# A change to a kernel

A Trainium2 kernel in raw Bass. Each change is traced through the code before it is run; then its result is given, and at the end why.

## The inputs

From the reference program:

~~~python
kernel_name = 'mk_conv_preact_d2_conv_nhwc768_r2_3e757d'
~~~

The reference program's inputs, by name, type and shape:

~~~text
x: float32 [4, 32, 32, 384]
L0_conv_in_proj_w: float32 [384, 384]
L0_conv_conv_w: float32 [192, 1, 3, 3]
L0_conv_conv_b: float32 [192]
L0_conv_x_proj_w: float32 [4, 56, 192]
L0_conv_dt_projs_w: float32 [4, 192, 24]
L0_conv_dt_projs_b: float32 [4, 192]
L0_conv_A_logs: float32 [768, 16]
L0_conv_Ds: float32 [768]
L0_conv_out_norm_g: float32 [192]
L0_conv_out_norm_b: float32 [192]
L0_conv_out_proj_w: float32 [384, 192]
L1_conv_router_w: float32 [4, 384]
L1_conv_router_b: float32 [4]
L1_conv_fc1_w: float32 [4, 96, 384]
L1_conv_fc1_b: float32 [4, 96]
L1_conv_fc2_w: float32 [4, 384, 96]
L1_conv_fc2_b: float32 [4, 384]
~~~

## The kernel

This version passes the check below. Parts that the changes do not touch are left out, as marked.

~~~python
from contextlib import ExitStack
import concourse.bass as bass
from concourse import mybir
F32 = mybir.dt.float32
BF16 = mybir.dt.bfloat16
ALU = mybir.AluOpType
ACT = mybir.ActivationFunctionType
AX_X = mybir.AxisListType.X
P = 128
BATCH = 4
HW = 32
L = HW * HW
# ... lines 13 to 15 left out
DI = 192
HALF = DI - P
# ... lines 18 to 37 left out
BLK = 8
# ... lines 39 to 43 left out
CARRIES = {(2, 11): 0, (2, 12): 1, (2, 14): 2, (2, 15): 3, (3, 8): 4, (3, 11): 5}
ROUND_AT = (7, 10, 13)
ROUNDS = 3
AHEAD = 2
LN2 = 0.693147
LOG_MAX = 80.0
Y_STORED = 16 * 3
LAST_U = UNITS - 1
KINDS = (2, 0, 1)
XD = ((0, 2, 1, 3), (0, 1, 2, 3))
def need(eng, semaphore, value):
    if isinstance(value, int) and value <= 0:
        return
    eng.wait_ge(semaphore, value)
def neighbours(chunk):
    assert C // GN_GROUPS <= P
    return [c for c in range(NC) if abs(c - chunk) <= 1]
def halves():
    return [slice(q * BANK, (q + 1) * BANK) for q in range(L // BANK)]
def unit_of(u):
    return u // 4, u // 2 % 2, u % 2
def chunks_of(u):
    order = [("Z", ch) for ch in range(4)] + [("BT", 0)]
    if u % 2 == 0:
        order += [("UT", ch) for ch in range(4)]
    return order + [("DUP", i) for i in range(4)]
CHUNK = {}
for _u in range(UNITS):
    for _what in chunks_of(_u):
        CHUNK[(_u, *_what)] = len(CHUNK)
def chunk_slot(what, i):
    return {"Z": (0, 1, 2, 3), "BT": (4,), "UT": (5, 7, 10, 13), "DUP": (16, 17, 18, 19)}[what][i]
def u_load(b, what):
    return 3 * b + ("flat", "turned", "skip").index(what)
def by_block(t):
    return t.rearrange("p (j k) -> p k j", k=BLK)
def turned_from(t):
    return t.rearrange("p (j k w) -> p k w j", k=BLK, w=HW)
def turned_to(t):
    return t.rearrange("p (k w j) -> p k w j", k=BLK, w=HW)
def load_rows(sp, d, keep, shared, u):
    b, o, s = unit_of(u)
    rows = keep["rows"]
    sp.dma_start(rows[0:R], d["xd"][b, o, s * PR:s * PR + R]).then_inc(shared["rows_in"], 16)
    sp.dma_start(rows[PR:PR + N], d["xd"][b, o, 2 * PR + s * N:2 * PR + (s + 1) * N]).then_inc(shared["rows_in"], 16)
def load_u(sp, d, keep, shared, b, what):
    part = slice(b % 2 * HALF, (b % 2 + 1) * HALF)
    src = d["u"][b // 2] if what == "skip" else d["ub"][b // 2, ("flat", "turned").index(what)]
    sp.dma_start(keep["u01"][:], src[b % 2]).then_inc(shared["u_in"], 16)
    for lh in range(2):
        dst, rest = keep["u2"][lh * HALF:(lh + 1) * HALF], src[2, part]
        if what == "skip":
            sp.dma_start(dst, rest[:, halves()[lh]]).then_inc(shared["u_in"], 16)
        else:
            sp.dma_start(dst.rearrange("c (k j) -> c k j", k=BLK),
                         rest.rearrange("c (k r j) -> c k r j", k=BLK, r=2)[:, :, lh]).then_inc(shared["u_in"], 16)
def round_cols(r):
    return slice(r * BANK, (r + 1) * BANK)
def tokens(t, blk):
    return t[:, blk * P:(blk + 1) * P]
class Units:
    def __init__(self, nc, ctx, keep, ys, shared):
        def sb(name, shape, dt=F32):
            return ctx.enter_context(nc.sbuf_tensor("m_" + name, shape, dt))
        def sem(name):
            return ctx.enter_context(nc.semaphore("m_" + name))
        self.nc, self.keep, self.shared = nc, keep, shared
        flat = {k: ys[k][:].rearrange("p a l -> p (a l)") for k in ("y0", "y1")}
        self.zs, self.ez = flat["y0"][:, 0:ROUNDS * BANK], flat["y0"][:, ROUNDS * BANK:]
        self.dt_of = self.zs.rearrange("p (k c) -> p k c", k=BLK)
        self.lnz = flat["y1"][:, 0:ROUNDS * BANK]
        self.dup = (ys["y1"], sb("dup", [P, CG, L]))
        self.wz = flat["y1"][:, ROUNDS * BANK:]
        self.ut = sb("ut", [P, BLK, DI])
        self.dtut = sb("dtut", [P, 2, BLK, DI])
        self.bt = sb("bt", [P, 2, N, BLK])
        self.amin = sb("amin", [P, UNITS // BATCH * STEPS])
        self.aneg = sb("aneg", [P, UNITS // BATCH * STEPS])
        self.dsum = sb("dsum", [P, 2])
        self.dd = keep["area"][:].rearrange("p a l -> p (a l)").rearrange("p (n k j) -> p n k j", n=N, k=BLK)
# ... lines 124 to 129 stand in the diff
        self.dsum_ready = sem("dsum_ready")
        self.abs_ready = sem("abs_ready")
        self.exp_ready = sem("exp_ready")
        self.w_ready = sem("w_ready")
        self.ln_ready = sem("ln_ready")
        self.short_ready = sem("short_ready")
        self.log_ready = sem("log_ready")
        self.floor_ready = sem("floor_ready")
        self.dt_ready = sem("dt_ready")
        self.dtu_ready = sem("dtu_ready")
        self.d_even = sem("d_even")
        self.d_odd = sem("d_odd")
        self.b_row = sem("b_row")
        self.dup_in = [sem(f"dup_in{g}") for g in range(CG)]
    def build_d(self, eng, tt, u, piece):
        eng.wait_ge(self.chunk_taken, CHUNK[u, "BT", 0] + 1)
        need(eng, self.b_row, STEPS * (u - 1) + 6 * (piece + 1) if u else 0)
        rows_n = slice(4 * piece, 4 * piece + 4)
        shape = [P, 4 * BLK, HALF]
        tt(self.dd[:, rows_n].rearrange("p n k j -> p (n k) j"),
           self.bt[:, u % 2, rows_n].rearrange("p n k -> p (n k)").unsqueeze(2).broadcast_to(shape),
           self.keep["mask"][:].unsqueeze(1).broadcast_to(shape), ALU.mult).then_inc(self.d_odd if piece % 2 else self.d_even, 1)
    def double(self, sp, u, groups):
        for g in groups:
            sp.wait_ge(self.chunk_taken, CHUNK[u, "DUP", 1 if g < 2 else 3] + 1)
            have = slice(HALF, P) if g == 1 else slice(0, HALF)
            lack = slice(0, HALF) if g == 1 else slice(HALF, P)
            sp.dma_start(self.dup[u % 2][lack, g], self.dup[u % 2][have, g]).then_inc(self.dup_in[g], 16)
    def chunk(self, pe, u, what, i):
        b, o, s = unit_of(u)
        pm, rows, u01, u2, eye = self.pm, self.keep["rows"], self.keep["u01"], self.keep["u2"], self.keep["eye"]
        need(pe, self.chunk_taken, CHUNK[u, what, i])
        if what == "Z":
            pe.wait_ge(self.shared["rows_in"], 16 * 2 * (u + 1))
            for x in range(2):
                mm = pe.matmul(pm[:, x * DI:(x + 1) * DI], tokens(rows[0:R + 1], 2 * i + x), self.keep["wdt"][:, o + 2 * s],
                               start=True, stop=True)
        if what == "BT":
            for blk in range(BLK):
                mm = pe.transpose(pm[:, blk * N:(blk + 1) * N], tokens(rows[PR:PR + N], blk), eye[PR:PR + N, PR:PR + N])
        if what == "UT":
# ... lines 171 to 183 stand in the diff
            here = slice(r * HALF, (r + 1) * HALF)
            for blk in range(BLK):
                mm = pe.transpose(pm[0:chans.stop - chans.start, blk::BLK], self.dt_of[here, blk, chans], eye[here, here])
        mm.then_inc(self.chunk_done, 1)
    def take_chunk(self, act, u, what, i):
        nc, pm = self.nc, self.pm
        act.wait_ge(self.chunk_done, CHUNK[u, what, i] + 1)
        if what == "Z":
            need(act, self.dtu_ready, u)
            need(act, self.dt_ready, ROUNDS * u)
            dst, src = self.zs[:, 2 * DI * i:2 * DI * (i + 1)], pm[:, 0:2 * DI]
        if what == "BT":
            need(act, self.d_even, 2 * (u - 1))
            need(act, self.d_odd, 2 * (u - 1))
            dst = self.bt[:, u % 2].rearrange("p n k -> p k n")
            src = pm[:, 0:BLK * N].rearrange("p (k n) -> p k n", k=BLK)
        if what == "UT":
            need(act, self.dtu_ready, u)
            dst, src = self.ut[:, 2 * i:2 * i + 2], pm[:, 0:2 * DI].rearrange("p (x c) -> p x c", x=2)
        if what == "DUP":
            cols = halves()[i % 2]
            if i < 2:
                nc.scalar.copy(self.dup[u % 2][HALF:P, 1, cols], pm[HALF:P])
            dst, src = self.dup[u % 2][0:HALF, 0 if i < 2 else 2, cols], pm[0:HALF]
        if what == "Z" and u:
            nc.scalar.copy(dst, src)
            nc.scalar.activation(self.ez[:, 2 * DI * i:2 * DI * (i + 1)], src, ACT.Abs).then_inc(self.chunk_taken, 1)
        else:
            nc.scalar.copy(dst, src).then_inc(self.chunk_taken, 1)
    def exponent(self, act, u, part):
        nc, zs, ez = self.nc, self.zs, self.ez
        if part == 0:
            act.wait_ge(self.chunk_taken, CHUNK[u, "Z", 3] + 1)
            nc.scalar.activation(ez, zs, ACT.Abs).then_inc(self.abs_ready, 1)
        if part == 1:
            if u:
                act.wait_ge(self.chunk_taken, CHUNK[u, "Z", 3] + 1)
            else:
                act.wait_ge(self.abs_ready, 1)
            nc.scalar.activation(ez, ez, ACT.Exp, scale=-1.0).then_inc(self.exp_ready, 1)
        if part == 2:
            act.wait_ge(self.exp_ready, u + 1)
            nc.scalar.activation(self.wz, ez, ACT.Identity, bias=1.0).then_inc(self.w_ready, 1)
    def build_rows(self, act, u, piece, lo, hi):
        if lo == 0:
            act.wait_ge(self.chunk_taken, CHUNK[u, "BT", 0] + 1)
            need(act, self.b_row, STEPS * (u - 1) + 6 * (piece + 1) if u else 0)
        for at in range(lo, min(hi, 4 * BLK)):
            n, blk = 4 * piece + at // BLK, at % BLK
            row = self.nc.scalar.activation(self.dd[:, n, blk], self.keep["mask"][:], ACT.Identity,
                                            scale=self.bt[:, u % 2, n, blk:blk + 1])
        if hi >= 4 * BLK:
            row.then_inc(self.d_even, 1)
    def times_u(self, dve, u):
        dve.wait_ge(self.dt_ready, ROUNDS * (u + 1))
        dve.wait_ge(self.chunk_taken, CHUNK[u - u % 2, "UT", 3] + 1)
        need(dve, self.b_row, STEPS * (u - 1))
        self.nc.vector.tensor_tensor(self.dtut[:, u % 2].rearrange("p k c -> p (k c)"), self.zs, self.ut[:].rearrange("p k c -> p (k c)"),
                                     ALU.mult).then_inc(self.dtu_ready, 1)
class Norm:
    def __init__(self, nc, ctx, keep, ys):
        def sb(name, shape):
            return ctx.enter_context(nc.sbuf_tensor("n_" + name, shape, F32))
        def sem(name):
            return ctx.enter_context(nc.semaphore("n_" + name))
        self.nc, self.keep, self.ys = nc, keep, ys
        self.yt, self.sz = (ys[k][:].rearrange("p a l -> p (a l)").rearrange("p (t b c) -> p t b c", b=2, c=DI) for k in ("y1", "y0"))
        self.rest = keep["u01"][:].rearrange("p (t c) -> p t c", c=P)
        self.st = sb("st", [P, TT, 2, 6])
        self.mv = sb("mv", [P, TT, 2, 2])
        self.scale = sb("scale", [P, TT, 2])
        self.shift = sb("shift", [P, TT, 2])
        self.eps = sb("eps", [P, 1])
        self.y_in, self.sz_in = sem("y_in"), sem("sz_in")
        self.yt_done = sem("yt_done")
        self.yt_taken = sem("yt_taken")
        self.eps_ready = sem("eps_ready")
        self.stat_ready = sem("stat_ready")
        self.std_ready = sem("std_ready")
        self.shift_ready = sem("shift_ready")
# ... lines 264 to 271 left out
    def turn(self, pe, ps, t):
        for kind in range(KIND):
            mm = pe.transpose(ps[:, kind * P:(kind + 1) * P], self.ys["y0"][:, kind, t * P:(t + 1) * P], self.keep["eye"][:])
        mm.then_inc(self.yt_done, 1)
    def take(self, act, ps, pair, t):
        act.wait_ge(self.yt_done, pair * TT + t + 1)
        self.nc.scalar.copy(self.yt[:, t, :, 0:P], ps[:, 0:2 * P].rearrange("p (b c) -> p b c", b=2))
        return self.nc.scalar.copy(self.yt[:, t, :, P:DI], ps[:, 2 * P:3 * P].rearrange("p (b c) -> p b c", b=2))
# ... lines 280 to 304 left out
    def gate(self, dve, pair, half):
        ts = slice(half * TT // 2, (half + 1) * TT // 2)
        whole = self.yt[:, ts].rearrange("p t b c -> p (t b) c")
        shape = [P, TT, DI]
# ... lines 309 to 313 left out
        tt(self.rest[:, ts].rearrange("p t (b c) -> p t b c", b=2), self.yt[:, ts, :, P:DI], self.sz[:, ts, :, P:DI], ALU.mult)
# ... lines 315 to 317 left out
def head(nc, d, keep, keep_from, ys, m, shared):
    with ExitStack() as ctx:
        def sb(name, shape, dt=F32):
            return ctx.enter_context(nc.sbuf_tensor("h_" + name, shape, dt))
        def sem(name):
            return ctx.enter_context(nc.semaphore("h_" + name))
        eye, gavg = keep["eye"], keep["gavg"]
# ... lines 325 to 335 left out
        zt = sb("zt", [P, TT, 2 * DI])
# ... lines 337 to 348 left out
        weights_in = {name: sem(f"{name}_in") for name in ("eye", "gavg", "win", "conv_p", "wx")}
# ... lines 350 to 387 left out
        def _(sp):
# ... lines 389 to 405 left out
            weights(eye=eye)
# ... lines 407 to 450 left out
        def _(pe):
            pe.wait_ge(weights_in["eye"], 16)
# ... lines 453 to 457 left out
            def transposes(b):
                pe.wait_ge(x_in[b], 16)
                for c in range(NC):
                    buf = big_for("T", b, c)
                    for t in range(TT):
                        mm = pe.transpose(buf[:, t * P:(t + 1) * P], xin[b % 2][:, t, c * P:(c + 1) * P], eye[:])
# ... lines 464 to 483 left out
            def in_proj_x(pair, kinds):
                pe.wait_ge(xn_ready, 2 * (pair + 1))
                pe.wait_ge(weights_in["win"], 16)
                for kind in kinds:
                    buf = big_for("X", pair, kind)
                    for q in halves():
# ... lines 490 to 492 left out
                        else:
                            for b in range(2):
                                for c in range(NC):
                                    mm = pe.matmul(buf[b * HALF:(b + 1) * HALF, q], win[:, c, P:DI], xn[b][:, c, q],
                                                   start=(c == 0), stop=(c == NC - 1))
                    mm.then_inc(xh_done, 1)
            def in_proj_z(pair, tiles):
                for t in tiles:
                    i = pair * TT + t
                    need(pe, z_ready, i - 1)
                    for b in range(2):
                        for c in range(NC):
                            mm = pe.matmul(pz[i % 2][:, b * DI:(b + 1) * DI], xn[b][:, c, t * P:(t + 1) * P], win[:, c, DI:C],
                                           start=(c == 0), stop=(c == NC - 1))
                    mm.then_inc(z_done, 1)
            def x_proj(pair, ats):
                pe.wait_ge(weights_in["wx"], 16)
                bufs = [big_for("P", pair, at) for at in ats]
                for q in halves():
# ... lines 512 to 515 left out
                    for at, buf in zip(ats, bufs):
                        o, b = XD[pair][at] // 2, XD[pair][at] % 2
                        rest_rows = slice(b * HALF, (b + 1) * HALF)
# ... lines 519 to 564 left out
        def _(act):
# ... lines 566 to 582 left out
            def silu_z(pair, tiles):
                for t in tiles:
# ... lines 585 to 587 left out
                    nc.scalar.activation(zt[:, t], pz[i % 2][:, 0:2 * DI], ACT.Silu).then_inc(z_ready, 1)
# ... lines 589 to 641 left out
            for part in range(3):
                m.exponent(act, 0, part)
# ... lines 644 to 759 left out
def scan(nc, d, keep, ys, m, norm, shared):
    with ExitStack() as ctx:
        def sb(name, shape, dt=F32):
            return ctx.enter_context(nc.sbuf_tensor("s_" + name, shape, dt))
        def sem(name):
            return ctx.enter_context(nc.semaphore("s_" + name))
        eye, u01, u2 = (keep[k] for k in ("eye", "u01", "u2"))
        m.wz = sb("wz", [P, ROUNDS * BANK])[:]
        zs, ez, wz, pm, dd, dtut = m.zs, m.ez, m.wz, m.pm, m.dd, m.dtut
# ... lines 769 to 774 left out
        py = ctx.enter_context(nc.psum_tensor("s_py", [P, L], F32))
# ... lines 776 to 791 left out
        def flow(s):
            return slice(None, None, -1) if s else slice(None)
# ... lines 794 to 796 left out
        def _(sp):
            def load_crow(n):
# ... lines 799 to 801 left out
                for par in range(2):
                    row = d["xd"][b, o, 3 * PR + s * N + 2 * (n % NP) + par]
                    sp.dma_start(crow[par * HALF:(par + 1) * HALF, n % CROWS], row.partition_broadcast(HALF))\
                      .then_inc(crow_in[n % CROWS], 16)
            def store_y(b):
                sp.wait_ge(y_taken, 2 * (taken(b, 1) + 1))
                part = slice(b % 2 * HALF, (b % 2 + 1) * HALF)
                sp.dma_start(d["y"][b // 2, b % 2], y01[:]).then_inc(y_stored[b // 2], 16)
                rows = d["y"][b // 2, 2, part].rearrange("c (h x w) -> x c h w", x=2, w=HW // 2)
                for x in range(2):
                    sp.dma_start(rows[x], y2[x * HALF:(x + 1) * HALF].rearrange("c (h w) -> c h w", w=HW // 2))\
# ... lines 813 to 846 left out
        def _(pe):
            def spread_b(u, i):
# ... lines 849 to 856 left out
                for blk in range(BLK):
                    for r in range(2):
                        here = slice(r * HALF, (r + 1) * HALF)
                        for par in range(2):
                            mm = pe.matmul(pb[par * HALF:(par + 1) * HALF, step % 2, r * BANK + blk:(r + 1) * BANK:BLK],
                                           dtut[here, u % 2, blk, g * HALF:(g + 1) * HALF], dd[here, 2 * n + par, blk],
                                           start=True, stop=True)
                mm.then_inc(b_row, 1)
            def carry(b, piece, made):
                pe.wait_ge(y_added, made)
                if piece < 4:
                    q, w = halves()[piece // 2], piece % 2
                    mm = pe.matmul(py[:, q].rearrange("p (w h) -> p w h", h=HW)[:, w * HW // 4:(w + 1) * HW // 4], eye[:],
                                   y01[:].rearrange("p (h w) -> p w h", w=HW)[:, piece * HW // 4:(piece + 1) * HW // 4],
                                   start=False, stop=False)
                else:
                    for x in range(2):
                        lh = x ^ (piece - 4)
                        here, cols = slice(lh * HALF, (lh + 1) * HALF), slice(x * HW // 2, (x + 1) * HW // 2)
                        mm = pe.matmul(py2[x * HALF:(x + 1) * HALF].rearrange("p (w h) -> p w h", h=HW)[:, :, lh * HW // 2:(lh + 1) * HW // 2],
                                       eye[here, here], y2[here].rearrange("p (h w) -> p w h", w=HW)[:, cols], start=False, stop=False)
                mm.then_inc(y_carried, 1)
                pe.wait_ge(y_carried, len(CARRIES) * b + piece + 1)
            def add_y(n, part):
                b, o, s = unit_of(n // NP)
                first, last = n % (2 * NP) == 0, n % (2 * NP) == 2 * NP - 1
                if first and part == 0:
                    need(pe, y_taken, 2 * taken(b, o))
                at = n % TRIPLES * CG
                pe.wait_ge(hc_ready, 2 * n + (1 if part == 0 else 2))
                need(pe, y_added, CG * n + part)
                for r in range(2):
                    here = slice(r * HALF, (r + 1) * HALF)
                    into = (part + r) % CG
                    opens, closes = first and part == (0, 0, 1)[into], last and part == (2, 1, 2)[into]
                    for x in range(2):
                        if into < 2:
                            dst, src = py[x * HALF:(x + 1) * HALF, halves()[into]], h[here, at + x, halves()[into]]
                        else:
                            dst, src = py2[x * HALF:(x + 1) * HALF], h[here, at + 2, halves()[x]]
                        mm = pe.matmul(dst, eye[here, here], src, start=opens, stop=closes)
# ... lines 898 to 901 left out
            for u in range(UNITS):
                for i in range(STEPS):
# ... lines 904 to 914 left out
                    elif 6 <= i < 6 + TT:
# ... lines 916 to 920 left out
                        norm.turn(pe, pm, t)
# ... lines 922 to 924 left out
        def _(act):
            def logarithm(u, r):
# ... lines 927 to 929 left out
                nc.scalar.activation(pm[:], ez[:, round_cols(r)], ACT.Ln, bias=1.0).then_inc(ln_ready, 1)
# ... lines 931 to 949 left out
            for u in range(UNITS):
                b, o, s = unit_of(u)
                for i in range(STEPS):
# ... lines 953 to 971 left out
                    if u == LAST_U and 6 <= i < 6 + TT:
                        norm.take(act, pm, 0, i - 6).then_inc(norm.yt_taken, 1)
# ... lines 974 to 977 left out
        def _(dve):
            def softplus(u, r, part):
                at = round_cols(r)
                count = ROUNDS * u + r + 1
                if part == 0:
                    dve.wait_ge(w_ready, u + 1)
                    dve.wait_ge(ln_ready, count)
                    nc.vector.scalar_tensor_tensor(pm[:], wz[:, at], -1.0, pm[:], ALU.add, ALU.subtract).then_inc(short_ready, 1)
                if part == 1:
                    dve.wait_ge(short_ready, count)
                    nc.vector.tensor_tensor(pm[:], ez[:, at], pm[:], ALU.subtract).then_inc(log_ready, 1)
                if part == 2:
                    dve.wait_ge(log_ready, count)
                    nc.vector.scalar_tensor_tensor(pm[:], ez[:, at], LN2, pm[:], ALU.mult, ALU.max).then_inc(floor_ready, 1)
                if part == 3:
                    dve.wait_ge(floor_ready, count)
                    nc.vector.scalar_tensor_tensor(zs[:, at], zs[:, at], 0.0, pm[:], ALU.max, ALU.add).then_inc(dt_ready, 1)
            def take_y(b):
# ... lines 996 to 999 left out
                nc.vector.scalar_tensor_tensor(y01[:], u01[:], dsum[:, 0:1], py[:], ALU.mult, ALU.add).then_inc(y_taken, 1)
                nc.vector.scalar_tensor_tensor(y2[:], u2[:], dsum[:, 1:2], py2[:], ALU.mult, ALU.add).then_inc(y_taken, 1)
# ... lines 1002 to 1051 left out
def tail(nc, d, keep, ys, norm, shared):
    with ExitStack() as ctx:
        def sb(name, shape, dt=F32):
            return ctx.enter_context(nc.sbuf_tensor("t_" + name, shape, dt))
        def sem(name):
            return ctx.enter_context(nc.semaphore("t_" + name))
        eye, gavg, wout, gam, bet, wr, rb, b1, b2, spread, eyeb = (
            keep[k] for k in ("eye", "gavg", "wout", "gam", "bet", "wr", "rb", "b1", "b2", "spread", "eyeb"))
# ... lines 1060 to 1149 left out
        sums = [s for s in order if s[0] in ("STA", "STB", "LG")]
# ... lines 1151 to 1153 left out
        def together(b):
            return slice(b, BATCH) if b >= 2 else slice(b, b + 1)
# ... lines 1156 to 1167 left out
        def _(sp):
            def load_xt(b, dst, chunks):
                sp.dma_start(dst, d["xt"][b, chunks].rearrange("c p l -> p c l")).then_inc(xt_in[b], 16)
            load_xt(0, area[:, 0:NC], slice(0, NC))
            load_xt(1, area[:, NC:2 * NC], slice(0, NC))
            load_xt(3, area[:, 2 * NC:BLK], slice(0, 2))
            load_xt(3, xt3[:].unsqueeze(1), slice(2, NC))
# ... lines 1175 to 1180 left out
            load_xt(2, area[:, 0:NC], slice(0, NC))
# ... lines 1182 to 1191 left out
        def _(pe):
# ... lines 1193 to 1195 left out
            def gated_back(pair, kind, half):
                pe.wait_ge(norm.gate_ready, 2 * pair + half + 1)
                for t in range(half * TT // 2, (half + 1) * TT // 2):
                    mm = pe.transpose(big_of("BK", pair, kind)[:, t * P:(t + 1) * P], norm.gated(t, kind), eye[:])
# ... lines 1200 to 1203 left out
            def project_rest(b, c, q):
                r = slice(b % 2 * HALF, (b % 2 + 1) * HALF)
# ... lines 1206 to 1243 left out
            def logits(b):
                pe.wait_ge(small_taken, little.index(("LR", b)) + 1)
                need(pe, lg_ready, b)
                for j in range(TURN):
                    mm = pe.transpose(stat[:, LOGITS + j * P:LOGITS + (j + 1) * P], lrow[:, j * P:(j + 1) * P], eye[:])
# ... lines 1249 to 1267 left out
            def second_layer(b, t):
# ... lines 1269 to 1272 left out
                tok = slice(t * P, (t + 1) * P)
# ... lines 1274 to 1277 left out
                for c in range(NC):
                    mm = pe.matmul(ps[:, c * P:(c + 1) * P], x1[:, b, c, tok], eye[:], start=False, stop=(c == NC - 1),
# ... lines 1280 to 1487 left out
def kept(nc, ctx, d):
    def sb(name, shape, dt=F32):
        return ctx.enter_context(nc.sbuf_tensor("k_" + name, shape, dt))
    keep = dict(
        eye=sb("eye", [P, P]), eyeb=sb("eyeb", [P, P], BF16), gavg=sb("gavg", [P, NC * NC, P]),
        wout=sb("wout", [P, 2, C]),
        gam=sb("gam", [P, DI]), bet=sb("bet", [P, DI]), wr=sb("wr", [P, NC, PR]), rb=sb("rb", [P, EXPERTS]),
# ... lines 1495 to 1500 left out
    keep["u01"] = sb("u01", [P, L])
    keep["u2"] = sb("u2", [P, BANK])
    keep["wdt"] = sb("wdt", [R + 1, DIRS, DI])
    keep["apar"] = sb("apar", [P, DIRS * STEPS])
    keep["dpar"] = sb("dpar", [P, 2, DIRS])
    keep["mask"] = sb("mask", [P, HALF])
# ... lines 1507 to 1510 left out
def bass_vision_mamba_moe(nc, x, eye, win, wx, gavg, conv_p, ones, wdt, apar, dpar, mask, wout, ln_g, ln_b, wr, rb, w1, b1, w2, b2, spread, eyeb, out):
    def scratch(name, shape, dt=F32):
        return nc.dram_tensor("scratch_" + name, shape, dt, kind="Internal").ap()
    d = dict(
        x=x.rearrange("b h w c -> b (h w) c"), eye=eye, win=win, wx=wx, gavg=gavg, conv_p=conv_p, ones=ones, wdt=wdt,
        apar=apar, dpar=dpar, mask=mask, wout=wout, ln_g=ln_g, ln_b=ln_b, wr=wr, rb=rb, w1=w1, b1=b1, w2=w2, b2=b2, spread=spread, eyeb=eyeb,
        out=out.rearrange("b h w c -> b (h w) c"),
        xt=scratch("xt", (BATCH, NC, P, L)), sz=scratch("sz", (PAIRS, P, TT, 2 * DI)),
# ... lines 1519 to 1522 left out
        def sem(name):
            return ctx.enter_context(nc.semaphore(name))
# ... lines 1525 to 1538 left out
def lay_out(np, a):
# ... lines 1540 to 1542 left out
    o["eye"] = np.eye(P, dtype=f)
# ... lines 1544 to 1550 left out
    for r in range(2):
        w = xw[2 * r:2 * r + 2]
        for at, part in ((r * PR, slice(0, R)), (2 * PR + r * N, slice(R, R + N)), (3 * PR + r * N, slice(R + N, R + 2 * N))):
            cols = slice(at, at + part.stop - part.start)
            wx[:, 0, :, cols] = w[:, 0:P, part]
            wx[:, 1, 0:HALF, cols] = wx[:, 1, HALF:P, cols] = w[:, P:, part]
# ... lines 1557 to 1560 left out
    cp = np.concatenate([by_kind(a["L0_conv_conv_w"].reshape(DI, 9).T), by_kind(a["L0_conv_conv_b"][None])], -1)
    o["conv_p"] = np.ascontiguousarray(cp.transpose(1, 0, 2))
    wdt = np.zeros((R + 1, DIRS, DI), f)
# ... lines 1564 to 1566 left out
    logs = a["L0_conv_A_logs"].reshape(DIRS, CG, HALF, NP, 2)
    o["apar"] = np.ascontiguousarray(logs.transpose(4, 2, 0, 1, 3).reshape(P, DIRS * STEPS))
    skips = a["L0_conv_Ds"].reshape(DIRS, DI)
    o["dpar"] = np.ascontiguousarray(by_kind(skips)[[0, 2]].transpose(1, 0, 2))
    o["mask"] = np.concatenate([np.eye(HALF, dtype=f)] * 2)
# ... lines 1572 to 1587 left out
    o["eyeb"] = o["eye"].astype(np.dtype("bfloat16"))
    return o
_INS = ["x", "eye", "win", "wx", "gavg", "conv_p", "ones", "wdt", "apar", "dpar", "mask", "wout", "ln_g", "ln_b", "wr", "rb", "w1", "b1", "w2",
# ... lines 1591 to 1609 left out
~~~

## The check

Each version is built for the chip and then run in the instruction-level simulator with its race detector on. The run must end, and the outputs must be finite and agree with the reference within bounds. A version can fail by a data race, a semaphore race, a deadlock, NaN or inf, wrong values, a read of memory that it has not written, or a refusal by the build. The simulator fills memory that was never written with NaN and refuses most reads of bytes that still belong to an earlier tile. The race detector takes semaphore waits and drains, with what follows from them, as order. Queue order serves between TensorE's matmuls and transposes, except in the row-tile case below; on another engine it does not order a compute instruction's write after an earlier compute instruction's read, whatever the distance. It also counts as data races, when nothing orders them, two engines on one PSUM bank and 32-partition quadrant, reads included; two matmuls from different row tiles of one tiling mode into one bank and quadrant; and two Pool instructions in which different Q7 cores both read or both write the same 16 partitions, the cores being counted from each operand's start partition. A wait on an engine's compute instruction covers its earlier compute instructions. Most reads of SBUF or PSUM bytes last written under another tensor's name are refused, padding included.

## Change 1, to the kernel above

~~~diff
--- before.py
+++ after.py
@@ -124,6 +124,7 @@
         self.pm = ctx.enter_context(nc.psum_tensor("m_pm", [P, BANK], F32))
         self.chunk_done = sem("chunk_done")
         self.chunk_taken = sem("chunk_taken")
+        self.straight_done = sem("straight_done")
         self.amin_ready = sem("amin_ready")
         self.aexp_ready = sem("aexp_ready")
         self.aneg_ready = sem("aneg_ready")
@@ -171,13 +172,20 @@
             if u and i:
                 need(pe, self.dt_ready, ROUNDS * u + i - 1)
             pe.wait_ge(self.shared["u_in"], 16 * 3 * (u_load(b, ("flat", "turned")[o]) + 1))
-            for lh in range(2):
-                part = slice(lh * HALF, (lh + 1) * HALF)
+            for swap in range(2):
                 for x in range(2):
                     blk = 2 * i + x
-                    pe.matmul(pm[part, x * DI + P:(x + 1) * DI], u2[part, blk * HALF:(blk + 1) * HALF], eye[part, part],
-                              start=True, stop=True)
-                mm = pe.transpose(pm[:, lh * DI:lh * DI + P], tokens(u01[:], 2 * i + lh), eye[:])
+                    for toks in range(2):
+                        out = slice(toks * HALF, (toks + 1) * HALF)
+                        part = slice((toks ^ swap) * HALF, (toks ^ swap) * HALF + HALF)
+                        if swap == 0:
+                            pe.matmul(pm[out, x * DI + P:(x + 1) * DI], u2[out, blk * HALF:(blk + 1) * HALF], eye[out, out],
+                                      start=True, stop=True)
+                        mm = pe.matmul(pm[out, x * DI + part.start:x * DI + part.stop], tokens(u01[part], blk)[:, out], eye[part, part],
+                                       start=True, stop=True)
+                if swap == 0:
+                    mm.then_inc(self.straight_done, 1)
+                    pe.wait_ge(self.straight_done, 4 * (u // 2) + i + 1)
         if what == "DUP":
             pe.wait_ge(self.dt_ready, ROUNDS * (u + 1))
             r, chans = i % 2, slice(0, P) if i < 2 else slice(P, DI)
~~~

### Trace

1. The diff, hunk by hunk.
- Hunk 1 adds the semaphore `straight_done`.
- Hunk 2 replaces the UT body of `chunk`. The two full `pe.transpose` calls from `u01` become 64×64 matmuls against `eye[part, part]`, in two phases `swap = 0, 1`, with one increment and one wait on `straight_done` between them. It touches `pm` ([P, BANK] fp32, one PSUM bank), `u01`, `u2`, `eye`, and the `mm` that carries `chunk_done`.

2. What the old body left in `pm`. P = 128, DI = 192, HALF = 64. The transpose for `lh` wrote `pm[:, lh*192 : lh*192+128]` from block `2i+lh` of `u01`, so `pm[t, x*192 + c] = u01[c, blk*128 + t]`. The `u2` matmuls wrote `pm[part, x*192+128 : (x+1)*192]` for both partition halves and both `x`.

3. The new loop by hand, for any `i`. Row tile is the start partition of the operands, column tile that of the output.
- swap 0, x 0, toks 0: M1 `u2[0:64]` into partitions 0:64, columns 128:192; M2 `u01[0:64]`, tokens 0:64, into partitions 0:64, columns 0:64. Row tile 0.
- swap 0, x 0, toks 1: M3 `u2[64:128]` into partitions 64:128, columns 128:192; M4 `u01[64:128]`, tokens 64:128, into partitions 64:128, columns 64:128. Row tile 64.
- swap 0, x 1: M5 to M8, the same with columns moved by 192.
- swap 1, x 0, toks 0: `part` = 64:128, M9 into partitions 0:64, columns 64:128. Row tile 64.
- swap 1, x 0, toks 1: `part` = 0:64, M10 into partitions 64:128, columns 0:64. Row tile 0.
- swap 1, x 1: M11, M12, columns 256:320 and 192:256.

4. Are the values and the coverage the same? A matmul gives `lhsT.T @ rhs`. Here `lhsT = tokens(u01[part], blk)[:, out]` is [64 channels, 64 tokens] and `rhs` is a 64×64 identity, so output element (t, c) is `u01[part.start + c, blk*128 + out.start + t]`, written at partition `out.start + t`, column `x*192 + part.start + c`. That equals the formula of step 2. All four pairs (out, part) occur for each `x`, so together with the `u2` matmuls columns 0:384 are written on all 128 partitions, which is what `take_chunk` reads with `pm[:, 0:2 * DI]`. The `u2` matmul has the old operands with `out` in place of `part`. For `i = 3`, `x = 1`, `blk = 7`: `u01` columns 896:1024 of L = 1024 and `u2` columns 448:512; both end at the edge.

5. Does a later `start=True` spoil an earlier result in the bank? The Trainium skill, page "PSUM — Partial Sum Buffer", states that a first matmul clears the written-bits of its bank and quadrants but leaves the data. Every matmul here has `start=True, stop=True` and overwrites its own columns, so none depends on a bit. The other users of `pm` shown are `start=True` matmuls, transposes and ScalarE or VectorE accesses.

6. Are the operands legal? `lhsT` and `rhs` both start at `part.start`, 0 or 64, and the output starts at 0 or 64 in PSUM as fp32. Off-diagonal tiles already occur in `spread_b`, and the Trainium skill, page "TensorE: Matmul & The Clock Gate", allows row and column positions at 0/32/64/96 taken from those start partitions. `u01` and `eye` are both F32.

7. Do two row tiles meet in one bank and quadrant? In swap 0, row tile 0 writes only quadrants 0 and 1, and row tile 64 only quadrants 2 and 3. In swap 1, row tile 64 writes quadrants 0 and 1, and row tile 0 quadrants 2 and 3. Within each phase there is no shared quadrant. Across phases, M9 (row 64) follows M1, M2, M5, M6 (row 0) in quadrants 0 and 1, and M10 (row 0) follows M3, M4, M7, M8 in quadrants 2 and 3. These pairs need a wait. After swap 0, `mm` is M8, which carries `then_inc(self.straight_done, 1)`, and `pe.wait_ge(self.straight_done, ...)` stands before M9. A wait on M8 covers M1 to M7, provided the value waited for is this chunk's own increment.

8. The count `4 * (u // 2) + i + 1`. `chunks_of` gives four UT chunks to even `u` only, one increment each. For u = 0: 1, 2, 3, 4. For u = 2: 5 to 8. For u = 4: 9 to 12. For the last even unit U: 2U+1 to 2U+4. This is exact if UT chunks are issued in rising `u` and `i`. `CHUNK` numbers them so, `chunk_slot` gives rising slots (5, 7, 10, 13), and `need(pe, self.chunk_taken, CHUNK[u, what, i])` holds each chunk until all lower-numbered chunks are taken. The calling lines are left out. So before chunk (u, i) the semaphore is `4*(u//2) + i`, and the next increment cannot issue until this wait has passed: one increment alone meets each wait, and it precedes the wait in the same stream, so there is no cycle.

9. Does the count survive from `head` into `scan`? The semaphore is made in `Units.__init__` by the same `sem` as `chunk_done`, on the `ctx` of `Units`, and it is never cleared in the printed lines. The cumulative value is therefore the right form for unit 0 and for later units.

10. Neighbours on TensorE. Before M1 stand the unchanged waits on `chunk_taken`, `dt_ready` and `u_in`. The previous chunk's writes into `pm` are ordered through `chunk_done`, ScalarE's copy and `chunk_taken`, whatever their row tile. The removed block held no waits. After the loop `mm` is M12, a different instruction from M8, and it takes `then_inc(self.chunk_done, 1)`. ScalarE's wait on it covers M1 to M11; the tensor page cited in step 6 states that matmuls start and end in program order. The reads of `u01` and `u2` all still come before that increment, so a reload released by it, or by what follows from it, stays ordered; those release lines are left out. The bytes read are the same `u01` and `u2` bytes as before and a part of the `eye` bytes read before, under the same names.

11. Precision and resources. The `u01` part now passes through an fp32 matmul with an identity: each output is one product by 1.0 plus 63 products by 0.0 of finite loaded values, so at most rounding-level change is expected. One semaphore is added; the total cannot be formed from the printed lines, and the hardware has 256.

12. Weighing. No fault was found: values and coverage match, the count is exact, and no wait can starve. The riskiest new access is M9, row tile 64 writing quadrants 0 and 1 of `pm` after row tile 0 wrote there; it is closed by `pe.wait_ge(self.straight_done, 4 * (u // 2) + i + 1)`. The remaining doubt is the unseen semaphore total. The version is expected to pass.

Verdict before the run: it passes the check (chance of passing: 88 in 100).

### Result

The version passed the check.

## Why change 1 passed

A near version failed with a data race:

~~~text
PsumBankConflict: PSUM bank conflict (core 0): PE WRITE(m_pm) and the earlier PE WRITE(m_pm) both use PSUM bank 0, partitions 0-31, and nothing orders them: the earlier instruction is PE instruction #283 and engine PE is only synchronized with PE instructions through #276. PSUM collision: two Tensor Engine matmuls from different row tiles (stationary operands at SBUF partitions 0 and 64, tiling mode 64x64) write the same PSUM bank quadrant (partitions 0-63 and 0-63) without ordering. The PE array runs different row tiles of one tiling mode concurrently; on trn2 this is NRT error 1004 (PSUM_COLLISION) at 4 or more fp32 columns per matmul and silently wrong sums at 1-2 columns.
[cut]
~~~

From that version to this one:

~~~diff
--- before.py
+++ after.py
@@ -125,4 +125,5 @@
         self.chunk_done = sem("chunk_done")
         self.chunk_taken = sem("chunk_taken")
+        self.straight_done = sem("straight_done")
         self.amin_ready = sem("amin_ready")
         self.aexp_ready = sem("aexp_ready")
@@ -172,15 +173,18 @@
                 need(pe, self.dt_ready, ROUNDS * u + i - 1)
             pe.wait_ge(self.shared["u_in"], 16 * 3 * (u_load(b, ("flat", "turned")[o]) + 1))
-            for x in range(2):
-                blk = 2 * i + x
-                for toks in range(2):
-                    out = slice(toks * HALF, (toks + 1) * HALF)
-                    pe.matmul(pm[out, x * DI + P:(x + 1) * DI], u2[out, blk * HALF:(blk + 1) * HALF], eye[out, out], start=True, stop=True)
-                for swap in range(2):
+            for swap in range(2):
+                for x in range(2):
+                    blk = 2 * i + x
                     for toks in range(2):
                         out = slice(toks * HALF, (toks + 1) * HALF)
                         part = slice((toks ^ swap) * HALF, (toks ^ swap) * HALF + HALF)
+                        if swap == 0:
+                            pe.matmul(pm[out, x * DI + P:(x + 1) * DI], u2[out, blk * HALF:(blk + 1) * HALF], eye[out, out],
+                                      start=True, stop=True)
                         mm = pe.matmul(pm[out, x * DI + part.start:x * DI + part.stop], tokens(u01[part], blk)[:, out], eye[part, part],
                                        start=True, stop=True)
+                if swap == 0:
+                    mm.then_inc(self.straight_done, 1)
+                    pe.wait_ge(self.straight_done, 4 * (u // 2) + i + 1)
         if what == "DUP":
             pe.wait_ge(self.dt_ready, ROUNDS * (u + 1))
~~~

The UT chunk writes `pm`, one PSUM bank, from two row tiles: operands starting at partition 0 and at partition 64. With `swap == 0`, `part` equals `out`, so row tile 0 writes only partitions 0-63 and row tile 64 only partitions 64-127. With `swap == 1` the tiles cross over, and row tile 64 writes partitions 0-63.

The deciding rule is in the message: two matmuls from different row tiles of one tiling mode run concurrently and may not write one bank quadrant unordered. The Trainium skill, page "PSUM — Partial Sum Buffer", states the same for trn2.

`mm.then_inc(self.straight_done, 1)` on the eighth matmul and `pe.wait_ge(self.straight_done, 4 * (u // 2) + i + 1)` put all eight straight matmuls before the four crossed ones. The value is exact: four UT chunks per even `u`, one increment each.

The near version ran `for swap in range(2)` inside the `x` loop with no wait. Its message names two writes of `m_pm`, stationary operands at partitions 0 and 64, both into partitions 0-63. The earlier, #283, is likely a straight matmul with `toks` 0, and the later the crossed one. The old body needed no wait here: its 64×64 `u2` matmuls used `part` for operands and output alike. The check ran this version in the simulator, not on a chip.

The trace in hindsight. Step 7 decided it: it found the crossing of row tiles between `swap` 0 and 1, the pair the near version's message describes, and closed it with the wait on `straight_done`; step 8 recounts correctly (1 to 4, 5 to 8, 9 to 12).

Steps 8, 9 and 10 rested on left-out lines: the callers of `chunk`, any clearing of the semaphore, and the release of `u01` and `u2` for reload. Step 6 leaned partly on `spread_b`. Step 11's rounding estimate was a guess. The pass settles these, and the semaphore total, for the build and the simulator only.

To carry over. When a full transpose or matmul is split into 64×64 tiles that share one PSUM bank, list each matmul's operand start partition against its output quadrants, and check that a semaphore wait with an exact count, or an explicit drain, stands wherever a quadrant passes from one row tile to the other.
